# Reordering of the Vector engine's per-block one-hot and window-add work in layer 0, with fewer drain warm-up matmuls

A Trainium2 kernel in raw Bass, reviewed for correctness before it was run.

## The reference

~~~python
import numpy as np
import jax
import jax.numpy as jnp
def _softmax(x, axis=-1):
    return jax.nn.softmax(x, axis=axis)
def _gelu(x):
    return jax.nn.gelu(x, approximate=True)
def _silu(x):
    return jax.nn.silu(x)
def _sigmoid(x):
    return jax.nn.sigmoid(x)
def _layernorm(x, axis=-1, eps=1e-05):
    m = jnp.mean(x, axis=axis, keepdims=True)
    v = jnp.var(x, axis=axis, keepdims=True)
    return (x - m) / jnp.sqrt(v + eps)
def _scatter_add(tgt, idx, src, axis=0):
    return tgt.at[idx].add(src)
def _segment_sum(src, seg, n):
    return jax.ops.segment_sum(src, seg, n)
kernel_name = 'mk_gnn_resnorm_d2_gnn_r32_7a5b5e'
def setup_inputs(seed: int=0):
    np.random.seed(seed)
    _w = jnp.asarray
    def _rec_inputs():
        import jax
        import jax.numpy as jnp
        _gk = jax.random.key(seed)
        x = -8.776e-05 + 1 * jax.random.normal(jax.random.fold_in(_gk, 1), (625, 256), jnp.float32)
        _s = jax.random.randint(jax.random.fold_in(_gk, 2), (10000,), 0, 625, jnp.int32)
        _d = jax.random.randint(jax.random.fold_in(_gk, 3), (10000,), 0, 625, jnp.int32)
        _loop = jnp.arange(625, dtype=jnp.int32)
        src = jnp.concatenate([_s, _d, _loop])
        dst = jnp.concatenate([_d, _s, _loop])
        _o = jnp.argsort(dst, stable=True)
        src = src[_o]
        dst = dst[_o]
        edge_attr_256 = -8.513e-05 + 0.999844 * jax.random.normal(jax.random.fold_in(_gk, 12), (20625, 256), jnp.float32)
        edge_attr_64 = 0.000312547 + 1.00004 * jax.random.normal(jax.random.fold_in(_gk, 13), (20625, 64), jnp.float32)
        return (x, src, dst, edge_attr_256, edge_attr_64)
    x, src, dst, edge_attr_256, edge_attr_64 = _rec_inputs()
    def _L0_gnn_setup():
        import jax, jax.numpy as jnp
        import numpy as np
        N_NODES = 625
        N_EDGES = 10000
        IN_F = 256
        OUT_F = 256
        EDGE_F = 256
        def _mlp2(x, W1, b1, W2, b2):
            return jax.nn.relu(x @ W1 + b1) @ W2 + b2
        key = jax.random.key(seed)
        ks = jax.random.split(key, 12)
        def lin(k, fan_in, shape):
            bound = 1.0 / np.sqrt(fan_in)
            return jax.random.uniform(k, shape, jnp.float32, -bound, bound)
        node_feat = jax.random.normal(ks[0], (N_NODES, IN_F), jnp.float32)
        edge_feat = jax.random.normal(ks[1], (N_EDGES, EDGE_F), jnp.float32)
        src = jax.random.randint(ks[2], (N_EDGES,), 0, N_NODES, jnp.int32)
        dst = jax.random.randint(ks[3], (N_EDGES,), 0, N_NODES, jnp.int32)
        We1 = lin(ks[4], EDGE_F, (EDGE_F, 2 * EDGE_F))
        be1 = lin(ks[5], EDGE_F, (2 * EDGE_F,))
        We2 = lin(ks[6], 2 * EDGE_F, (2 * EDGE_F, IN_F))
        be2 = lin(ks[7], 2 * EDGE_F, (IN_F,))
        Wn1 = lin(ks[8], IN_F, (IN_F, 2 * IN_F))
        bn1 = lin(ks[9], IN_F, (2 * IN_F,))
        Wn2 = lin(ks[10], 2 * IN_F, (2 * IN_F, OUT_F))
        bn2 = lin(ks[11], 2 * IN_F, (OUT_F,))
        eps = jnp.zeros((1,), jnp.float32)
        return {'node_feat': node_feat, 'edge_feat': edge_feat, 'src': src, 'dst': dst, 'We1': We1, 'be1': be1, 'We2': We2, 'be2': be2, 'Wn1': Wn1, 'bn1': bn1, 'Wn2': Wn2, 'bn2': bn2, 'eps': eps}
    _L0_gnn_all = _L0_gnn_setup()
    _L0_gnn_in = {k: v for k, v in _L0_gnn_all.items() if k in ('We1', 'be1', 'We2', 'be2', 'Wn1', 'bn1', 'Wn2', 'bn2', 'eps')}
    del _L0_gnn_all
    def _L1_gnn_setup():
        import jax, jax.numpy as jnp
        import numpy as np
        N, E, H, DE = (10000, 250000, 256, 64)
        EPS = 1e-05
        def _lin_init(k, fan_in, shape):
            s = 1.0 / np.sqrt(fan_in)
            return jax.random.uniform(k, shape, jnp.float32, -s, s)
        key = jax.random.key(seed)
        ks = jax.random.split(key, 12)
        x = jax.random.normal(ks[0], (N, H), jnp.float32)
        edge_index = jax.random.randint(ks[1], (2, E), 0, N)
        edge_attr = jax.random.normal(ks[2], (E, DE), jnp.float32)
        d_in = H + DE
        W1 = _lin_init(ks[3], d_in, (d_in, H))
        b1 = _lin_init(ks[4], d_in, (H,))
        W2 = _lin_init(ks[5], H, (H, H))
        b2 = _lin_init(ks[6], H, (H,))
        Wg = _lin_init(ks[7], d_in, (d_in, H))
        bg = _lin_init(ks[8], d_in, (H,))
        gamma = jnp.ones((H,), jnp.float32)
        beta = jnp.zeros((H,), jnp.float32)
        return {'x': x, 'edge_index': edge_index, 'edge_attr': edge_attr, 'W1': W1, 'b1': b1, 'W2': W2, 'b2': b2, 'Wg': Wg, 'bg': bg, 'gamma': gamma, 'beta': beta}
    _L1_gnn_all = _L1_gnn_setup()
    _L1_gnn_in = {k: v for k, v in _L1_gnn_all.items() if k in ('W1', 'b1', 'W2', 'b2', 'Wg', 'bg', 'gamma', 'beta')}
    del _L1_gnn_all
    return {'x': x, 'src': src, 'dst': dst, 'edge_attr_256': edge_attr_256, 'edge_attr_64': edge_attr_64, 'L0_gnn_We1': _L0_gnn_in['We1'], 'L0_gnn_be1': _L0_gnn_in['be1'], 'L0_gnn_We2': _L0_gnn_in['We2'], 'L0_gnn_be2': _L0_gnn_in['be2'], 'L0_gnn_Wn1': _L0_gnn_in['Wn1'], 'L0_gnn_bn1': _L0_gnn_in['bn1'], 'L0_gnn_Wn2': _L0_gnn_in['Wn2'], 'L0_gnn_bn2': _L0_gnn_in['bn2'], 'L0_gnn_eps': _L0_gnn_in['eps'], 'L1_gnn_W1': _L1_gnn_in['W1'], 'L1_gnn_b1': _L1_gnn_in['b1'], 'L1_gnn_W2': _L1_gnn_in['W2'], 'L1_gnn_b2': _L1_gnn_in['b2'], 'L1_gnn_Wg': _L1_gnn_in['Wg'], 'L1_gnn_bg': _L1_gnn_in['bg'], 'L1_gnn_gamma': _L1_gnn_in['gamma'], 'L1_gnn_beta': _L1_gnn_in['beta']}
def reference(x, src, dst, edge_attr_256, edge_attr_64, L0_gnn_We1, L0_gnn_be1, L0_gnn_We2, L0_gnn_be2, L0_gnn_Wn1, L0_gnn_bn1, L0_gnn_Wn2, L0_gnn_bn2, L0_gnn_eps, L1_gnn_W1, L1_gnn_b1, L1_gnn_W2, L1_gnn_b2, L1_gnn_Wg, L1_gnn_bg, L1_gnn_gamma, L1_gnn_beta):
    import jax
    import jax.numpy as jnp
    def _L0_gnn_ref(node_feat, edge_feat, src, dst, We1, be1, We2, be2, Wn1, bn1, Wn2, bn2, eps):
        import jax, jax.numpy as jnp
        import numpy as np
        N_NODES = 625
        N_EDGES = 10000
        IN_F = 256
        OUT_F = 256
        EDGE_F = 256
        def _mlp2(x, W1, b1, W2, b2):
            return jax.nn.relu(x @ W1 + b1) @ W2 + b2
        e = _mlp2(edge_feat, We1, be1, We2, be2)
        msg = jax.nn.relu(node_feat[src] + e)
        out_h = jax.ops.segment_sum(msg, dst, num_segments=N_NODES)
        out = _mlp2((1.0 + eps[0]) * node_feat + out_h, Wn1, bn1, Wn2, bn2)
        return out
    def _L1_gnn_ref(x, edge_index, edge_attr, W1, b1, W2, b2, Wg, bg, gamma, beta):
        import jax, jax.numpy as jnp
        import numpy as np
        N, E, H, DE = (10000, 250000, 256, 64)
        EPS = 1e-05
        def _lin_init(k, fan_in, shape):
            s = 1.0 / np.sqrt(fan_in)
            return jax.random.uniform(k, shape, jnp.float32, -s, s)
        src, dst = (edge_index[0], edge_index[1])
        ei = jnp.concatenate([x[src], edge_attr], axis=-1)
        core = jnp.maximum(ei @ W1 + b1, 0.0) @ W2 + b2
        gate = jax.nn.sigmoid(ei @ Wg + bg)
        msg = gate * core
        agg = jax.ops.segment_sum(msg, dst, num_segments=x.shape[0])
        out = agg + x
        mu = jnp.mean(out, axis=-1, keepdims=True)
        var = jnp.var(out, axis=-1, keepdims=True)
        out = (out - mu) * jax.lax.rsqrt(var + EPS) * gamma + beta
        return out
    edge_index = jnp.stack([src, dst])
    x = _layernorm(x + _L0_gnn_ref(x, edge_attr_256, src, dst, L0_gnn_We1, L0_gnn_be1, L0_gnn_We2, L0_gnn_be2, L0_gnn_Wn1, L0_gnn_bn1, L0_gnn_Wn2, L0_gnn_bn2, L0_gnn_eps), axis=-1)
    x = _layernorm(x + _L1_gnn_ref(x, edge_index, edge_attr_64, L1_gnn_W1, L1_gnn_b1, L1_gnn_W2, L1_gnn_b2, L1_gnn_Wg, L1_gnn_bg, L1_gnn_gamma, L1_gnn_beta), axis=-1)
    return x
_drawn_inputs = setup_inputs
def setup_inputs(seed=0):
    import zlib
    import numpy as np
    out = dict(_drawn_inputs(seed))
    spreads = {'L1_gnn_gamma': (1.0, 0.2), 'L1_gnn_beta': (0.0, 0.1)}
    factors = {'L0_gnn_be1': 5.742, 'L0_gnn_bn1': 8.0, 'L0_gnn_bn2': 8.0, 'L1_gnn_bg': 6.117}
    for name, (base, spread) in spreads.items():
        noise = np.random.default_rng([zlib.crc32(name.encode()), seed]).standard_normal(out[name].shape)
        drawn = base * np.exp(spread * noise) if base else spread * noise
        out[name] = jnp.asarray(drawn.astype(out[name].dtype))
    for name, factor in factors.items():
        out[name] = (out[name] * factor).astype(out[name].dtype)
    return out
~~~

## The kernel before

This version passed the check below.

Parts that the change does not touch are left out, as marked.

~~~python
from contextlib import ExitStack
import concourse.bass as bass
from concourse import mybir
F32 = mybir.dt.float32
F32R = mybir.dt.float32r
BF16 = mybir.dt.bfloat16
I32 = mybir.dt.int32
U32 = mybir.dt.uint32
ALU = mybir.AluOpType
ACT = mybir.ActivationFunctionType
AX = mybir.AxisListType
P = 128
NODES = 625
NT = 5
NP = NODES // NT
NHALF = (320, 305)
FIN_GROUPS = ((0, 3), (3, 5))
OUT_ORDER = ((0, 0), (1, 3), (1, 4), (0, 1), (0, 2))
EDGES = 20625
BLK = 512
TPB = BLK // P
NBLK = -(-EDGES // BLK)
LAST_TILES = -(-(EDGES - (NBLK - 1) * BLK) // (2 * P)) * 2
TILES = (NBLK - 1) * TPB + LAST_TILES
FULL_TILES = EDGES // P
TAIL = EDGES - FULL_TILES * P
D = 256
KD = D // P
HID = 512
KH = HID // P
DE = 64
WIN = 64
NWIN = -(-NODES // WIN)
ACC = NODES + WIN - 1
LN_EPS = 1e-5
WARM_START, WARM_DRAIN, WARM_NODE, WARM_EDGE, WARM_SUMS = 15, 14, 10, 40, 6
PAD_DST = -100000
LAG = 5
PAIRS = (NBLK - LAG) // 2 - 1
assert LAG + 2 * PAIRS == NBLK - 2 and 2 * DE == P and TPB == 4
def run_steps(eng, step, last, first=0, pairs=PAIRS):
    for b in range(first, LAG):
        step(b, b // 2, b % 2)
    with eng.Fori(0, pairs) as i:
        step(2 * i + LAG, i + LAG // 2, LAG % 2)
        step(2 * i + LAG + 1, i + (LAG + 1) // 2, (LAG + 1) % 2)
    for b in range(LAG + 2 * pairs, last + 1):
        step(b, b // 2, b % 2)
def at_least(b, k):
    return b >= k if isinstance(b, int) else True
def inside(b):
    return 0 <= b < NBLK if isinstance(b, int) else True
def tiles_of(b):
    return LAST_TILES if isinstance(b, int) and b == NBLK - 1 else TPB
def pairs_of(b):
    return tiles_of(b) // 2
def gnn_two_layers(nc, x, xT, src, dst, dst_first, efT, eaT, We1, be1, We2, be2, Wn1, bn1, Wn2, bn2, eps,
                   W1, b1, W2, b2, Wg, bg, gamma, beta, out):
    with ExitStack() as ctx:
        def sb(name, shape, dt=F32):
            return ctx.enter_context(nc.sbuf_tensor(name, shape, dt))
        def sem(name):
            return ctx.enter_context(nc.semaphore(name))
        def two(name):
            return [sem(name + "0"), sem(name + "1")]
        xtab = nc.dram_tensor("xtab", [NODES, D], F32, kind="Internal").ap()
        ptab = nc.dram_tensor("ptab", [NODES, 2 * D], F32, kind="Internal").ap()
        we1_raw = sb("we1_raw", [P, KD, HID])
        we2_raw = sb("we2_raw", [P, KH, D])
        w2_raw = sb("w2_raw", [P, KD, D])
        wp_raw = sb("wp_raw", [P, 2 * D])
        we1 = [sb(f"we1_{n}", [P, KD, HID], F32R) for n in "hl"]
        we2 = [sb(f"we2_{n}", [P, KH, D], F32R) for n in "hl"]
        w2 = [sb(f"w2_{n}", [P, KD, D], F32R) for n in "hl"]
        wp_hi = sb("wp_hi", [P, 2 * D], F32R)
        wp = sb("wp", [P, 2 * D], F32R)
        wx = sb("wx", [P, KD, 2 * D])
        wn1 = sb("wn1", [P, KD, HID])
        wn2 = sb("wn2", [P, KH, D])
        b2pad_raw = sb("b2pad_raw", [P, D])
        b2hi = sb("b2hi", [P, D], F32R)
        b2r = sb("b2r", [P, D], F32R)
        ones_r = sb("ones_r", [P, P], F32R)
        be1c = sb("be1c", [P, KH])
        bn1c = sb("bn1c", [P, KH])
        be2b = sb("be2b", [P, D])
        bn2b = sb("bn2b", [NP, D])
        bpb = sb("bpb", [NP, 2 * D])
        ones1 = sb("ones1", [1, P])
        ones_f = sb("ones_f", [P, P])
        gamma_b = sb("gamma_b", [P, D])
        beta_b = sb("beta_b", [P, D])
        epsp1 = sb("epsp1", [P, 1])
        ident = sb("ident", [P, P])
        xn = sb("xn", [NP, NT, D])
        acc = sb("acc", [P, KD, ACC])
        hT = sb("hT", [P, KD, NODES])
        yn = sb("yn", [NP, NT, D])
        xb2 = yn
        x1 = sb("x1", [NP, NT, D])
        stats = sb("stats", [NP, NT, 6])
        mv = sb("mv", [NP, NT, 2])
        sd = sb("sd", [NP, NT])
        rstd = sb("rstd", [NP, NT])
        shift = sb("shift", [NP, NT])
        ln_eps = sb("ln_eps", [NP, 1])
        table_in = sb("table_in", [1, 1])
        src_all = sb("src_all", [P, TILES], I32)
        src_slot = sb("src_slot", [P, 2, TPB], I32)
        turn = sb("turn", [1, 1])
        dst_i = sb("dst_i", [P, TILES], I32)
        dst_f = sb("dst_f", [P, TILES])
        dst_r = sb("dst_r", [P, TILES])
        first_i = sb("first_i", [1, NBLK], I32)
        first_f = sb("first_f", [1, NBLK])
        clamp = sb("clamp", [P, TILES])
        off = sb("off", [P, 1])
        off_i = sb("off_i", [1, 1], I32)
        iota = sb("iota", [P, NWIN * WIN])
        raw = sb("raw", [P, 2, KD, BLK])
        xh = sb("xh", [P, 2, KD, BLK], F32R)
        xl = sb("xl", [P, 2, KD, BLK], F32R)
        hh = sb("hh", [P, 2, KH, BLK], F32R)
        hl = sb("hl", [P, 2, KH, BLK], F32R)
        hf = sb("hf", [P, 2, BLK])
        xg = sb("xg", [P, 2, TPB, 2 * D])
        mf_gate = sb("mf_gate", [P, 2, 2, TPB, D])
        mf = mf_gate[:, 0, :, :, :]
        gate = mf_gate[:, 1, :, :, :]
        mp = [sb(f"mp_{n}", [P, 2, TPB, D], BF16) for n in range(3)]
        r1T = xg[:, :, :, :].rearrange("p a t d -> p (a t d)")[:, 0:KH * NODES].rearrange("p (k n) -> p k n", k=KH)
        pt = mf_gate[0:NP, :, :, :, :].rearrange("p g a t d -> p (g a t d)")[:, 0:NT * 2 * D].rearrange("p (t d) -> p t d", t=NT)
        onehot = sb("onehot", [P, 2, TPB, WIN], BF16)
        bank = [ctx.enter_context(nc.psum_tensor(f"bank{i}", [P, 512], F32)) for i in range(8)]
        s_we1, s_we2, s_w2, s_wp = two("s_we1_"), sem("s_we2"), sem("s_w2"), sem("s_wp")
# ... lines 136 to 140 left out
        L = [{n: sem(f"{n}_l{k}") for n in
# ... lines 142 to 161 left out
        def _(sp):
            def load0(b, half, q):
                if at_least(b, 2):
                    sp.wait_ge(L[0]["lo_done"], b - 1)
                sp.dma_start(raw[:, q, :, 0:tiles_of(b) * P], efT[:, :, bass.ds(b * BLK, tiles_of(b) * P)]).then_inc(loaded[0][q], 16)
            def load1(b, half, q):
                if at_least(b, 2):
                    sp.wait_ge(L[1]["lo_done"], b - 1)
                else:
                    sp.wait_ge(L[0]["lo_done"], NBLK)
                sp.dma_start(raw[0:DE, q, 0, 0:tiles_of(b) * P], eaT[:, bass.ds(b * BLK, tiles_of(b) * P)]).then_inc(loaded[1][q], 16)
                sp.dma_start(raw[DE:P, q, 0, 0:tiles_of(b) * P], eaT[:, bass.ds(b * BLK, tiles_of(b) * P)]).then_inc(loaded[1][q], 16)
            load0(0, 0, 0)
            for j, cols in enumerate(we1_halves):
# ... lines 176 to 194 left out
            sp.dma_start(wn2[:, :, :], rows(Wn2, D)).then_inc(s_nodew, 16)
            sp.dma_start(hT[:, :, :], rows(xT, NODES)).then_inc(s_nodew, 16)
            sp.dma_start(bn2b[:, :], bn2.partition_broadcast(NP)).then_inc(s_nodew, 16)
            sp.dma_start(bpb[:, 0:D], b1.partition_broadcast(NP)).then_inc(s_nodew, 16)
            sp.dma_start(bpb[:, D:2 * D], bg.partition_broadcast(NP)).then_inc(s_nodew, 16)
            sp.dma_start(gamma_b[:, :], gamma.partition_broadcast(P)).then_inc(s_nodew, 16)
            sp.dma_start(beta_b[:, :], beta.partition_broadcast(P)).then_inc(s_nodew, 16)
            run_steps(sp, load0, NBLK - 1, first=4)
            load1(0, 0, 0)
            load1(1, 0, 1)
            for t in range(NT):
                sp.wait_ge(p_done, t + 1)
                sp.dma_start(ptab[t * NP:(t + 1) * NP, :], pt[:, t, :]).then_inc(s_ptab, 16)
            run_steps(sp, load1, NBLK - 1, first=2)
            for g, t in OUT_ORDER:
                sp.wait_ge(res_done[g], t - FIN_GROUPS[g][0] + 1)
# ... lines 211 to 213 left out
        def _(pool):
            pool.dma_start(first_i[:, :], dst_first).then_inc(s_idx, 16)
            pool.dma_start(dst_i[:, :], dst).then_inc(s_idx, 16)
            pool.dma_start(src_all[:, :], src).then_inc(s_src, 16)
            def slots(k, b, q):
                nc.gpsimd.tensor_copy(src_slot[:, q, 0:tiles_of(b)], src_all[:, bass.ds(b * TPB, tiles_of(b))]).then_inc(L[k]["slot_done"], 1)
            def gather(k, b, half, q, table, width):
                if at_least(b, 2):
                    pool.wait_ge(L[k]["m_done" if k == 0 else "gate_in"], 2 * (b - 1))
                    if k == 1:
                        pool.wait_ge(L[1]["h_mm"], KD * (b - 1))
                pool.wait_ge(L[k]["slot_done"], b + 1)
                nc.gpsimd.tensor_tensor(turn[:, :], iota[0:1, 0:1], iota[0:1, 0:1], ALU.subtract)
                for t in range(tiles_of(b)):
                    nc.gpsimd.indirect_dma_start(
                        xg[:, q, t, 0:width], None, table,
                        bass.IndirectOffsetOnAxis(ap=src_slot[:, q, t:t + 1].bitcast(U32), axis=0),
                    ).then_inc(gathered[k][q], 16)
                if at_least(b, 1):
                    pool.wait_ge(gathered[k][1 - q], 64 * (half + (q == 1)))
                if not isinstance(b, int) or b + 1 < NBLK:
                    slots(k, b + 1, 1 - q)
                else:
                    slots(k, 0, 1 - q)
            def lo(k, b, q, n):
# ... lines 239 to 242 left out
            def step0(b, half, q):
                gather(0, b, half, q, xtab, D)
                if not isinstance(b, int) or b + 2 < NBLK:
                    lo(0, b + 2, q, KD)
            pool.wait_ge(L[0]["lo_done"], 1)
            lo(0, 1, 1, KD)
            nc.gpsimd.iota(iota[:, :], [[1, NWIN * WIN]], base=0, channel_multiplier=0,
                           allow_small_or_imprecise_dtypes=True).then_inc(pool_const, 1)
            nc.gpsimd.memset(b2pad_raw[:, :], 0.0).then_inc(pool_const, 1)
# ... lines 252 to 265 left out
            def step1(b, half, q):
                if not isinstance(b, int) or b + 1 < NBLK:
                    gather(1, b + 1, half + (q == 1), 1 - q, ptab, 2 * D)
                if inside(b - 2):
                    part2_last(b - 2, q)
                if not isinstance(b, int) or b + 1 < NBLK:
                    lo(1, b + 1, 1 - q, 1)
            pool.wait_ge(gathered[0][0], all_gathered(NBLK - 1, (NBLK - 1) // 2))
# ... lines 274 to 285 left out
        def _(act):
            def hi(k, b, half, q, n):
                act.wait_ge(loaded[k][q], (16 if k == 0 else 32) * (half + 1))
                if at_least(b, 2):
                    act.wait_ge(L[k]["h_mm" if k == 0 else "u_mm"], (b - 1) * (KH if k == 0 else 2))
                    act.wait_ge(L[k]["lo_done"], b - 1)
                elif k == 1:
# ... lines 293 to 316 left out
            def part0(k, b, q, c):
# ... lines 318 to 323 left out
                nc.scalar.activation(mp[0][:, q, tiles, :], mf[:, q, tiles, :],
                                     ACT.Relu if k == 0 else ACT.Copy).then_inc(L[k]["mp0_done"], 1)
            def part1(k, b, q, c):
                tiles = slice(2 * c, 2 * c + 2)
                act.wait_ge(L[k]["rest_done"], 2 * b + c + 1)
                nc.scalar.activation(mp[1][:, q, tiles, :], mf[:, q, tiles, :], ACT.Copy).then_inc(L[k]["mp1_done"], 1)
            def step0(b, half, q):
                second = inside(b - 2) and pairs_of(b - 2) == 2
                if second:
                    part0(0, b - 2, q, 1)
# ... lines 334 to 340 left out
                if inside(b - 1):
                    part0(0, b - 1, 1 - q, 0)
                if not isinstance(b, int) or b + 2 < NBLK:
                    hi(0, b + 2, half + 1, q, KD)
                if inside(b - 1):
# ... lines 346 to 383 left out
            def step1(b, half, q):
                if inside(b):
                    rh(b, q, 0)
                if inside(b - 2) and pairs_of(b - 2) == 2:
                    part1(1, b - 2, q, 1)
                if inside(b):
                    rh(b, q, 1)
                if not isinstance(b, int) or b + 1 < NBLK:
                    hi(1, b + 1, half + (q == 1), 1 - q, 1)
                if inside(b - 1):
# ... lines 394 to 401 left out
            for n in range(2 * len(FIN_GROUPS)):
                first, end = FIN_GROUPS[n % len(FIN_GROUPS)]
                root(NT + n + 1, slice(first, end))
            act.wait_ge(shift_done, 1)
            for t in range(*FIN_GROUPS[0]):
# ... lines 407 to 409 left out
        def _(pe):
            def scatter(k, b, q, gen):
                S = L[k]
                pe.wait_ge(S["mp2_done"], 2 * b + pairs_of(b))
                if k == 1:
                    pe.wait_ge(S["mp2_pool"], b + 1)
                for w in range(NWIN if gen else 1):
                    n = NWIN * b + w if gen else b
                    u = w % 2 if gen else q
                    pe.wait_ge(S["oh_done"], n + 1)
                    if at_least(b, 2) or w >= 2 or (gen and at_least(b, 1)):
                        pe.wait_ge(S["acc_done"], n - 1)
                    for f in range(KD):
                        for t in range(tiles_of(b)):
                            for part, m in enumerate(mp):
                                mm = nc.tensor.matmul(bank[6 + u][:, f * WIN:(f + 1) * WIN], m[:, q, t, f * P:(f + 1) * P],
                                                      onehot[:, u, t, :], start=(t == 0 and part == 0),
                                                      stop=(t == tiles_of(b) - 1 and part == len(mp) - 1))
                    mm.then_inc(S["summed" if w == (NWIN - 1 if gen else 0) else "window_mm"], 1)
            def h_mm(b, q, chunks=range(KH)):
                pe.wait_ge(L[0]["hi_done"], b + 1)
# ... lines 431 to 440 left out
            def z_mm(b, q):
                if not at_least(b, 1):
                    pe.wait_ge(hi_w, 3)
                    pe.wait_ge(lo_w, 3)
# ... lines 445 to 454 left out
            def layer0(gen):
                def step(b, half, q):
                    if inside(b):
                        h_mm(b, q)
                    if inside(b - 1):
                        z_mm(b - 1, 1 - q)
                    if not inside(b - 1):
                        keep_warm(WARM_DRAIN, bank[0])
                    if inside(b - 2):
                        scatter(0, b - 2, q, gen)
                run_steps(pe, step, NBLK + 1, first=1)
            def keep_warm(n, spare=bank[7]):
                for _ in range(n):
                    nc.tensor.matmul(spare[:, 0:P], ones_f[:, :], ones_f[:, :], start=True, stop=True)
            pe.wait_ge(prep, 1)
            keep_warm(WARM_START)
            pe.wait_ge(hi_w, 1)
            pe.wait_ge(lo_w, 1)
# ... lines 473 to 482 left out
            pe.wait_ge(flag_ready, 1)
            outside = pe.value_load(off_i[0:1, 0:1], min_val=0, max_val=1)
            with pe.If(outside < 1):
                layer0(False)
            with pe.Else():
                layer0(True)
            keep_warm(WARM_NODE, bank[0])
            pe.wait_ge(s_nodew, 16 * 10)
            for c in range(2):
# ... lines 492 to 500 left out
            def n2(t):
                pe.wait_ge(r1_done, KH if (t + 1) * NP <= NHALF[0] else 2 * KH)
                if t >= 2:
                    pe.wait_ge(y_done, t - 1)
# ... lines 505 to 554 left out
            def u_mm(b, q):
                if not at_least(b, 1):
                    pe.wait_ge(L[1]["hi_done"], b + 1)
                    pe.wait_ge(L[1]["lo_done"], b + 1)
# ... lines 559 to 567 left out
            def c_tile(b, q, t):
                c = t // 2
                if t == 0:
                    pe.wait_ge(L[1]["rl_done"], KD * (b + 1))
                if t % 2 == 0 and at_least(b, 1):
                    pe.wait_ge(L[1]["m_done"], 2 * (b - 1) + c + 1)
                passes = [(ones_r[:, :], b2r[:, :])]
                passes += [(v[:, q, k, t * P:(t + 1) * P], w2[w][:, k, :]) for k in range(KD) for v, w in ((hh, 0), (hh, 1), (hl, 0))]
                for n, (lhs, rhs) in enumerate(passes):
                    mm = nc.tensor.matmul(bank[4 + c][:, (t % 2) * D:(t % 2 + 1) * D], lhs, rhs, start=(n == 0), stop=(n == len(passes) - 1))
                if t % 2:
                    mm.then_inc(L[1]["z_mm"], 1)
            def layer1(gen):
                def step(b, half, q):
                    if not at_least(b, 1):
                        u_mm(b, q)
                        th_mm(b, half, q)
                    elif inside(b):
                        th_mm(b, half, q)
                        u_mm(b, q)
                    if inside(b - 1):
                        for t in range(tiles_of(b - 1)):
                            c_tile(b - 1, 1 - q, t)
                    if not inside(b - 1) and at_least(b, 1):
                        keep_warm(WARM_DRAIN, bank[0])
                    if inside(b - 2):
                        scatter(1, b - 2, q, gen)
                run_steps(pe, step, NBLK + 1)
            pe.wait_ge(hi_w, 6)
            pe.wait_ge(lo_w, 6)
            keep_warm(WARM_EDGE)
            with pe.If(outside < 1):
                layer1(False)
            with pe.Else():
                layer1(True)
            keep_warm(WARM_SUMS, bank[0])
            pe.wait_ge(L[1]["all_summed"], 1)
            for t in range(NT):
                for k in range(KD):
                    mm = nc.tensor.transpose(bank[t][0:NP, k * P:(k + 1) * P], acc[:, k, t * NP:(t + 1) * NP], ident[:, :])
                mm.then_inc(fin_mm, 1)
        @block.vector
        def _(dve):
            nprep = [0]
            def p_step(ins):
                nprep[0] += 1
                ins.then_inc(prep, 1)
                dve.wait_ge(prep, nprep[0])
            nc.vector.memset(ones_f[:, :], 1.0)
            nc.vector.memset(ln_eps[:, :], LN_EPS)
            p_step(nc.vector.memset(ones1[:, :], 1.0))
            dve.wait_ge(L[0]["hi_done"], 1)
            nc.vector.tensor_tensor(xl[:, 0, :, :], raw[:, 0, :, :], xh[:, 0, :, :].bitcast(F32), ALU.subtract).then_inc(L[0]["lo_done"], 1)
            for j, cols in enumerate(we1_halves):
                dve.wait_ge(hi_w, j + 1)
                nc.vector.tensor_tensor(we1[1][:, :, cols], we1_raw[:, :, cols], we1[0][:, :, cols].bitcast(F32), ALU.subtract).then_inc(lo_w, 1)
            dve.wait_ge(s_idx, 32)
            p_step(nc.vector.tensor_copy(first_f[:, :], first_i[:, :]))
            p_step(nc.vector.tensor_copy(dst_f[:, :], dst_i[:, :]))
            dve.wait_ge(base_ps, 1)
            full = (NBLK - 1) * TPB
            nc.vector.tensor_tensor(dst_r[:, 0:full].rearrange("p (b t) -> p b t", t=TPB),
                                    dst_f[:, 0:full].rearrange("p (b t) -> p b t", t=TPB),
                                    bank[6][:, 0:NBLK - 1].rearrange("p (b o) -> p b o", o=1).broadcast_to([P, NBLK - 1, TPB]), ALU.subtract)
            p_step(nc.vector.tensor_tensor(dst_r[:, full:TILES], dst_f[:, full:TILES],
                                           bank[6][:, NBLK - 1:NBLK].broadcast_to([P, LAST_TILES]), ALU.subtract))
            p_step(nc.vector.tensor_scalar(clamp[:, :], dst_r[:, :], 0.0, float(WIN - 1), ALU.max, ALU.min))
            p_step(nc.vector.tensor_tensor(clamp[:, :], clamp[:, :], dst_r[:, :], ALU.not_equal))
            p_step(nc.vector.tensor_reduce(off[:, :], clamp[:, 0:FULL_TILES], AX.X, ALU.add))
            p_step(nc.vector.tensor_tensor(off[0:TAIL, :], off[0:TAIL, :], clamp[0:TAIL, FULL_TILES:FULL_TILES + 1], ALU.add))
            dve.wait_ge(s_x, 32)
            for t in range(NT):
                nc.vector.tensor_tensor(xb2[:, t, :], xn[:, t, :], be2b[0:NP, :], ALU.add).then_inc(xb2_ready, 1)
            dve.wait_ge(off_ps, 1)
            nc.vector.tensor_scalar(off_i[:, :], bank[7][0:1, 0:1], 1.0, None, ALU.min).then_inc(flag_ready, 1)
            dve.wait_ge(hi_w, 3)
            nc.vector.tensor_tensor(we2[1][:, :, :], we2_raw[:, :, :], we2[0][:, :, :].bitcast(F32), ALU.subtract).then_inc(lo_w, 1)
            def window_multiplied(S, b, gen, w):
                if w == (NWIN - 1 if gen else 0):
                    dve.wait_ge(S["summed"], b + 1)
                else:
                    dve.wait_ge(S["window_mm"], (NWIN - 1) * b + w + 1)
            def one_hot(k, b, q, gen, w=0):
                S = L[k]
                nt = tiles_of(b)
                u = w % 2 if gen else q
                if gen and w >= 2:
                    window_multiplied(S, b, gen, w - 2)
                elif gen and at_least(b, 1):
                    window_multiplied(S, b - 1, gen, NWIN - 2 + w)
                elif at_least(b, 2) and not gen:
                    window_multiplied(S, b - 2, gen, 0)
                which = dst_f if gen else dst_r
                nc.vector.tensor_tensor(
                    onehot[:, u, 0:nt, :],
                    iota[:, w * WIN:(w + 1) * WIN].rearrange("p (o w) -> p o w", o=1).broadcast_to([P, nt, WIN]),
                    which[:, bass.ds(b * TPB, nt)].rearrange("p (t o) -> p t o", o=1).broadcast_to([P, nt, WIN]),
                    ALU.is_equal).then_inc(S["oh_done"], 1)
            def add_window(k, b, q, gen, w=0):
                S = L[k]
                n = NWIN * b + w if gen else b
                u = w % 2 if gen else q
                window_multiplied(S, b, gen, w)
                if w >= 1 or at_least(b, 1):
                    dve.wait_ge(S["acc_done"], n)
                elif k == 0:
                    dve.wait_ge(acc_zero, 1)
                else:
                    dve.wait_ge(xt_done, NT)
                first = w * WIN if gen else dve.value_load(first_i[0:1, bass.ds(b, 1)], min_val=0, max_val=NODES - 1)
                width = min(WIN, ACC - w * WIN) if gen else WIN
                where = acc[:, :, first:first + width] if gen else acc[:, :, bass.ds(first, WIN)]
                nc.vector.tensor_tensor(
                    where, where, bank[6 + u][:, 0:KD * WIN].rearrange("p (f w) -> p f w", f=KD)[:, :, 0:width],
                    ALU.add).then_inc(S["acc_done"], 1)
            def scatter_all(k, b, q):
                for w in range(NWIN):
                    one_hot(k, b, q, True, w)
                    add_window(k, b, q, True, w)
            def hl_chunk(b, q, m):
                e = tiles_of(b) * P
                dve.wait_ge(L[0]["h_evac"], KH * b + m + 1)
                if at_least(b, 2):
                    dve.wait_ge(L[0]["z_mm"], 2 * (b - 1))
                nc.vector.tensor_tensor(hl[:, q, m, 0:e], hf[:, m % 2, 0:e], hh[:, q, m, 0:e].bitcast(F32), ALU.subtract).then_inc(L[0]["hl_done"], 1)
            def m0(b, half, q, c):
                dve.wait_ge(L[0]["z_mm"], 2 * b + c + 1)
                if c == 0:
                    dve.wait_ge(gathered[0][q], all_gathered(b, half))
                nc.vector.tensor_tensor(mf[:, q, 2 * c:2 * c + 2, :], bank[4 + c][:, :].rearrange("p (t d) -> p t d", t=2),
                                        xg[:, q, 2 * c:2 * c + 2, 0:D], ALU.add).then_inc(L[0]["m_done"], 1)
            def rest(k, b, q, c):
                tiles = slice(2 * c, 2 * c + 2)
                dve.wait_ge(L[k]["mp0_done"], 2 * b + c + 1)
                m = mf[:, q, tiles, :]
                if k == 0:
                    ins = nc.vector.scalar_tensor_tensor(out=m, in0=m, scalar=0.0, in1=mp[0][:, q, tiles, :], op0=ALU.max, op1=ALU.subtract)
                else:
                    ins = nc.vector.tensor_tensor(m, m, mp[0][:, q, tiles, :], ALU.subtract)
                ins.then_inc(L[k]["rest_done"], 1)
            def part2(k, b, q, c):
                tiles = slice(2 * c, 2 * c + 2)
                dve.wait_ge(L[k]["mp1_done"], 2 * b + c + 1)
                if k == 1 and c == pairs_of(b) - 1:
                    tiles = slice(2 * c, 2 * c + 1)
                nc.vector.tensor_tensor(mp[2][:, q, tiles, :], mf[:, q, tiles, :], mp[1][:, q, tiles, :],
                                        ALU.subtract).then_inc(L[k]["mp2_done"], 1)
            def layer0(gen):
                def step(b, half, q):
                    second = inside(b - 2) and pairs_of(b - 2) == 2
                    if second:
                        rest(0, b - 2, q, 1)
                    if inside(b - 2) and not gen:
                        one_hot(0, b - 2, q, gen)
                    if inside(b):
                        hl_chunk(b, q, 0)
                    if second:
                        part2(0, b - 2, q, 1)
                    if inside(b):
                        for m in range(1, KH):
                            hl_chunk(b, q, m)
                    if inside(b - 1):
                        hb = half - (q == 0)
                        m0(b - 1, hb, 1 - q, 0)
                        rest(0, b - 1, 1 - q, 0)
                        if pairs_of(b - 1) == 2:
                            m0(b - 1, hb, 1 - q, 1)
                        part2(0, b - 1, 1 - q, 0)
                    if inside(b - 2):
                        if gen:
                            scatter_all(0, b - 2, q)
                        else:
                            add_window(0, b - 2, q, gen)
                run_steps(dve, step, NBLK + 1, first=1)
                dve.wait_ge(L[0]["acc_done"], NBLK * (NWIN if gen else 1))
            for m in range(KH):
                hl_chunk(0, 0, m)
            dve.wait_ge(s_small, 48)
            nc.vector.tensor_scalar(epsp1[:, :], epsp1[:, :], 1.0, None, ALU.add).then_inc(dve_const, 1)
            dve.wait_ge(flag_ready, 1)
            outside = dve.value_load(off_i[0:1, 0:1], min_val=0, max_val=1)
            with dve.If(outside < 1):
                layer0(False)
            with dve.Else():
                layer0(True)
            dve.wait_ge(s_nodew, 16 * 10)
            dve.wait_ge(dve_const, 1)
            for c in range(2):
                cols = slice(node_starts[c], node_starts[c] + NHALF[c])
                nc.vector.scalar_tensor_tensor(out=hT[:, :, cols], in0=hT[:, :, cols], scalar=epsp1[:, 0:1], in1=acc[:, :, cols],
                                               op0=ALU.mult, op1=ALU.add).then_inc(h0_ready, 1)
            for t in range(NT):
                nc.vector.tensor_tensor(xn[:, t, :], xn[:, t, :], bn2b[:, :], ALU.add).then_inc(xbn2_done, 1)
            dve.wait_ge(hi_w, 6)
            nc.vector.tensor_tensor(w2[1][:, :, :], w2_raw[:, :, :], w2[0][:, :, :].bitcast(F32), ALU.subtract).then_inc(lo_w, 1)
            nc.vector.tensor_copy(wp[0:DE, :], wp_hi[0:DE, :].bitcast(F32))
            nc.vector.tensor_tensor(wp[DE:P, :], wp_raw[DE:P, :], wp_hi[DE:P, :].bitcast(F32), ALU.subtract).then_inc(lo_w, 1)
            nc.vector.tensor_copy(ones_r[:, :], ones_f[:, :])
            nc.vector.memset(b2r[:, :].bitcast(F32), 0.0).then_inc(b2z, 1)
            dve.wait_ge(b2z, 1)
            nc.vector.tensor_copy(b2r[0:32, :], b2hi[0:32, :].bitcast(F32))
            nc.vector.tensor_tensor(b2r[32:64, :], b2pad_raw[32:64, :], b2hi[32:64, :].bitcast(F32), ALU.subtract).then_inc(lo_w, 1)
            nln = [0]
            def link(ins):
                nln[0] += 1
                ins.then_inc(lnstep, 1)
                dve.wait_ge(lnstep, nln[0])
            def layernorm1(t):
                tile = slice(t, t + 1)
                dve.wait_ge(n2_mm, t + 1)
                ins = nc.vector.tensor_tensor(yn[:, t, :], bank[4 + t % 2][0:NP, 0:D], xn[:, t, :], ALU.add)
                ins.then_inc(y_done, 1)
                dve.wait_ge(y_done, t + 1)
                link(nc.vector.bn_stats(stats[:, t, :], yn[:, t, :]))
                nc.vector.bn_aggr(mv[:, t, :], stats[:, t, :]).then_inc(ln, 1)
                dve.wait_ge(sq, t + 1)
                link(nc.vector.reciprocal(rstd[:, tile], sd[:, tile]))
                nc.vector.tensor_scalar(x1[:, t, :], yn[:, t, :], mv[:, t, 0:1], rstd[:, tile], ALU.subtract, ALU.mult).then_inc(x1_done, 1)
            def products_out(t):
                dve.wait_ge(p_mm, t + 1)
                nc.vector.tensor_tensor(pt[:, t, :], bank[2 + t % 2][0:NP, :], bpb[:, :], ALU.add).then_inc(p_done, 1)
            dve.wait_ge(xbn2_done, NT)
            for t in range(NT - 1):
                layernorm1(t)
            products_out(0)
            layernorm1(NT - 1)
            for t in range(1, NT):
                products_out(t)
            def gate_sum(b, half, q, c):
                dve.wait_ge(L[1]["u_mm"], 2 * b + c + 1)
                if c == 0:
                    dve.wait_ge(gathered[1][q], all_gathered(b, half))
                nc.vector.tensor_tensor(gate[:, q, 2 * c:2 * c + 2, :], bank[2 + c][:, :].rearrange("p (t d) -> p t d", t=2),
                                        xg[:, q, 2 * c:2 * c + 2, D:2 * D], ALU.add).then_inc(L[1]["gate_in"], 1)
            def rl(b, q, k):
                dve.wait_ge(L[1]["rh_done"], KD * b + k + 1)
                if at_least(b, 2):
                    dve.wait_ge(L[1]["z_mm"], 2 * (b - 1))
                e = tiles_of(b) * P
                nc.vector.scalar_tensor_tensor(out=hl[:, q, k, 0:e], in0=bank[k][:, 0:e], scalar=0.0, in1=hh[:, q, k, 0:e].bitcast(F32),
                                               op0=ALU.max, op1=ALU.subtract).then_inc(L[1]["rl_done"], 1)
            def m1(b, q, c):
                dve.wait_ge(L[1]["z_mm"], 2 * b + c + 1)
                dve.wait_ge(L[1]["gate_done"], b + 1)
                if at_least(b, 2):
                    dve.wait_ge(L[1]["mp2_pool"], b - 1)
                nc.vector.tensor_tensor(mf[:, q, 2 * c:2 * c + 2, :], bank[4 + c][:, :].rearrange("p (t d) -> p t d", t=2),
                                        gate[:, q, 2 * c:2 * c + 2, :], ALU.mult).then_inc(L[1]["m_done"], 1)
            def layer1(gen):
                def step(b, half, q):
                    if inside(b):
                        rl(b, q, 0)
                    if inside(b - 2) and pairs_of(b - 2) == 2:
                        part2(1, b - 2, q, 1)
                    if inside(b):
                        rl(b, q, 1)
                        gate_sum(b, half, q, 0)
                        if pairs_of(b) == 2:
                            gate_sum(b, half, q, 1)
                    if inside(b - 1):
                        m1(b - 1, 1 - q, 0)
                        if pairs_of(b - 1) == 2:
                            m1(b - 1, 1 - q, 1)
                        if not gen:
                            one_hot(1, b - 1, 1 - q, gen)
                        rest(1, b - 1, 1 - q, 0)
                    if inside(b - 3) and not gen:
                        add_window(1, b - 3, 1 - q, gen)
                    if inside(b - 1):
                        if pairs_of(b - 1) == 2:
                            rest(1, b - 1, 1 - q, 1)
                        part2(1, b - 1, 1 - q, 0)
                    if inside(b - 2) and gen:
                        scatter_all(1, b - 2, q)
                run_steps(dve, step, NBLK + 2)
# ... lines 843 to 847 left out
            def moments(tiles, value):
# ... lines 849 to 853 left out
                ins.then_inc(ln, 1)
            groups = [range(first, end) for first, end in FIN_GROUPS]
            for tiles in groups:
                dve.wait_ge(fin_mm, tiles[-1] + 1)
# ... lines 858 to 883 left out
def kernel(**inputs):
# ... lines 885 to 909 left out
    aps = [nc.dram_tensor(k, v.shape, mybir.dt.from_np(v.dtype), kind="ExternalInput").ap() for k, v in arrays.items()]
    aps.append(nc.dram_tensor("out_0", (NODES, D), F32, kind="ExternalOutput").ap())
# ... lines 912 to 915 left out
~~~

## The change

The change takes work off the Vector engine's critical path near the scatter. In layer 0's fast path the one-hot matrix of a block is built one pipeline step earlier, before that block's messages are summed, so TensorE finds it ready when the last message part arrives. The window's start index is loaded into a register before the semaphore waits, which hides the load's latency. The number of dummy matmuls that keep TensorE warm while the pipeline drains is trimmed from 14 to 12.

~~~diff
--- before.py
+++ after.py
@@ -32,9 +32,9 @@
 WIN = 64
 NWIN = -(-NODES // WIN)
 ACC = NODES + WIN - 1
 LN_EPS = 1e-5
-WARM_START, WARM_DRAIN, WARM_NODE, WARM_EDGE, WARM_SUMS = 15, 14, 10, 40, 6
+WARM_START, WARM_DRAIN, WARM_NODE, WARM_EDGE, WARM_SUMS = 15, 12, 10, 40, 6
 PAD_DST = -100000
 LAG = 5
 PAIRS = (NBLK - LAG) // 2 - 1
 assert LAG + 2 * PAIRS == NBLK - 2 and 2 * DE == P and TPB == 4
@@ -666,16 +666,16 @@
             def add_window(k, b, q, gen, w=0):
                 S = L[k]
                 n = NWIN * b + w if gen else b
                 u = w % 2 if gen else q
+                first = w * WIN if gen else dve.value_load(first_i[0:1, bass.ds(b, 1)], min_val=0, max_val=NODES - 1)
                 window_multiplied(S, b, gen, w)
                 if w >= 1 or at_least(b, 1):
                     dve.wait_ge(S["acc_done"], n)
                 elif k == 0:
                     dve.wait_ge(acc_zero, 1)
                 else:
                     dve.wait_ge(xt_done, NT)
-                first = w * WIN if gen else dve.value_load(first_i[0:1, bass.ds(b, 1)], min_val=0, max_val=NODES - 1)
                 width = min(WIN, ACC - w * WIN) if gen else WIN
                 where = acc[:, :, first:first + width] if gen else acc[:, :, bass.ds(first, WIN)]
                 nc.vector.tensor_tensor(
                     where, where, bank[6 + u][:, 0:KD * WIN].rearrange("p (f w) -> p f w", f=KD)[:, :, 0:width],
@@ -716,10 +716,8 @@
                 def step(b, half, q):
                     second = inside(b - 2) and pairs_of(b - 2) == 2
                     if second:
                         rest(0, b - 2, q, 1)
-                    if inside(b - 2) and not gen:
-                        one_hot(0, b - 2, q, gen)
                     if inside(b):
                         hl_chunk(b, q, 0)
                     if second:
                         part2(0, b - 2, q, 1)
@@ -727,8 +725,10 @@
                         for m in range(1, KH):
                             hl_chunk(b, q, m)
                     if inside(b - 1):
                         hb = half - (q == 0)
+                        if not gen:
+                            one_hot(0, b - 1, 1 - q, gen)
                         m0(b - 1, hb, 1 - q, 0)
                         rest(0, b - 1, 1 - q, 0)
                         if pairs_of(b - 1) == 2:
                             m0(b - 1, hb, 1 - q, 1)
~~~

## The check

The check is the build for the chip, then a run in the instruction-level simulator with its race detector on. The run must end, and the outputs must be finite and agree with the reference within bounds. The ways it can end:

A. it passes
B. a data race: two accesses to the same memory (SBUF, PSUM or DRAM) that nothing orders, a PSUM bank conflict among them
C. a semaphore race: a wait that different increments can meet, or an increment or clear that is not ordered with a wait and can change what the wait sees
D. deadlock or hang: instructions wait on each other for ever, whether the build finds the cycle, the simulator stops, or the run times out
E. NaN or inf turns up in an output or on the way
F. wrong values: finite, but they differ from the reference by more than the check allows
G. a read of memory that was never written or still holds another tile's data, or an access out of bounds
H. the build refuses the kernel: no space, an operand or instruction that the hardware rules do not allow, or a check of the builder such as low-precision accumulation
I. the chip stops the program with an error

## The review, before the run

**Coverage and indices.** The old `one_hot(0, b - 2, q, gen)` ran at steps 2..NBLK+1. The new `one_hot(0, b - 1, 1 - q, gen)` runs at steps 1..NBLK. With NBLK = 41, blocks 0..40 are each built once, in order. In the `Fori` body, b = 2i+5 has q = 1, so block 2i+4 takes slot 0, which is right. At b = 41, `tiles_of(40)` is LAST_TILES = 2, which is also right.

**onehot slots.** `one_hot(b-1)` writes slot 1-q, last read by `scatter(b-3)`. `window_multiplied(S, b - 2, gen, 0)`, with its own b equal to the step's b-1, waits for `summed >= b-2`, so scatter(b-3) has finished. scatter(b-2) reads the other slot. Safe.

**Deadlock.** scatter(b-3) runs in PE step b-1. It needs `mp2_done` from part2(b-3), whose second half is in DVE step b-1. It also needs `oh_done >= b-2` from DVE step b-2, and `acc_done >= b-4`. All are issued before the new wait. While block b exists, `hl_chunk(b, …)` already waits on h_mm(b), which PE issues after scatter(b-3). At b = 41, scatter(38) depends only on earlier DVE work. No cycle.

**oh_done and banks 6/7.** `oh_done` may now run one ahead of scatter. The waits are `>=` and DVE is the sole incrementer, so this is harmless. PE's rewrite of bank 6+u is held by `pe.wait_ge(S["acc_done"], n - 1)`, not by `oh_done`. The `mp` reads are held by `mp2_done`.

**value_load.** `first_i` is written only by a DMA counted in `s_idx`, and DVE waited for 32 long before. Raising the load above the waits adds no writer. The register is merely live a little longer.

**WARM_DRAIN.** Two fewer dummy matmuls go to bank 0 in the last drain step of each layer. Nothing counts them. Numerics are unchanged.

**What `one_hot` reads on its first trip.** It reads `dst_r` and `iota`. `dst_r` is DVE's own, closed by `p_step`. `iota` is written by GpSimd: `nc.gpsimd.iota(iota[:, :], …).then_inc(pool_const, 1)`. No `pool_const` wait appears in the DVE code up to this point, which is shown in full, so the order has to be transitive.

In the old code it was. one_hot(0) ran in step 2, after m0(0) in step 1 had executed `dve.wait_ge(gathered[0][q], …)`. GpSimd issues those gathers after the iota.

Now one_hot(0) runs in step 1, just before m0(0), so that wait has not happened yet. DVE's waits before it are `prep`, `hi_done` 1, `hi_w` up to 3, `s_idx`, `base_ps`, `s_x`, `off_ps`, `s_small`, `flag_ready` and `h_evac` up to 8. The only visible link to GpSimd compute is h_evac(1) ← h_mm(1) ← GpSimd's `lo(0, 1, 1, KD)`. That instruction stands before the iota in GpSimd's program, so its completion says nothing about the iota. For b = 0, `one_hot` has no wait of its own. `acc_zero` is first awaited in add_window at step 2.

In time the iota almost surely finishes first. h_mm(1), four evacuations and four `hl_chunk`s separate lo(0,1) from the read. Values and NaN are therefore unlikely symptoms, but a happens-before detector would still see an unordered write and read of `iota`.

An omitted line could rescue it. If SP waits on `pool_const` (for instance before loading `b2pad_raw`) ahead of load0(2), then ScalarE's hi(0,2) would carry the order into h_evac(1). b2 belongs to layer 1, so that load is more likely placed late.

Least trusted place: `one_hot(0, b - 1, 1 - q, gen)` at b = 1, reading `iota` ahead of the first `gathered` wait.

A 0.33, B 0.57, C 0.02, D 0.03, E 0.01, F 0.01, G 0.02, H 0.01, I 0.00

Forecast: B

## The result

The version failed with a data race.

~~~text
RaceCondition: Single-core race (core 0)
READ(iota) without proper synchronization with prior op WRITE(iota) which is Pool instruction #10, but this READ is only synchronized with Pool instructions through #9.
Prior Instruction I-195 :  PL Iota out=[dt.float32@iota_set:[[640, 128], [1, 640]]] pattern=[[1, 640]] base=0 channel_multiplier=0  update:S[pool_const]++1
Current Instruction I-9422 : DVE TensorTensor out=[dt.bfloat16@onehot_set:[[512, 128], [1, 256]]] in=[dt.float32@iota_set:[[640, 128], [0, 4], [1, 64]], dt.float32@dst_r_set:[[162, 128], [1, 4], [0, 64]]] op=AluOpType.is_equal  update:S[oh_done_l0]++1
~~~

## The repair

A later version passed the same check. Against the failing version:

~~~diff
--- before.py
+++ after.py
@@ -738,18 +738,19 @@
                             scatter_all(0, b - 2, q)
                         else:
                             add_window(0, b - 2, q, gen)
                 run_steps(dve, step, NBLK + 1, first=1)
                 dve.wait_ge(L[0]["acc_done"], NBLK * (NWIN if gen else 1))
             for m in range(KH):
                 hl_chunk(0, 0, m)
             dve.wait_ge(s_small, 48)
             nc.vector.tensor_scalar(epsp1[:, :], epsp1[:, :], 1.0, None, ALU.add).then_inc(dve_const, 1)
+            dve.wait_ge(pool_const, 1)
             dve.wait_ge(flag_ready, 1)
             outside = dve.value_load(off_i[0:1, 0:1], min_val=0, max_val=1)
             with dve.If(outside < 1):
                 layer0(False)
             with dve.Else():
                 layer0(True)
             dve.wait_ge(s_nodew, 16 * 10)
             dve.wait_ge(dve_const, 1)
             for c in range(2):
~~~

## Why

The fault is the new place of one call. In layer 0's fast path, `one_hot(0, b - 1, 1 - q, gen)` now stands before `m0(b - 1, hb, 1 - q, 0)`, one step earlier than the old `one_hot(0, b - 2, q, gen)`.

The call reads `iota`, which GpSimd writes with `nc.gpsimd.iota(iota[:, :], …).then_inc(pool_const, 1)`. The Vector code up to this point contains no wait on `pool_const`, so the order had to come through some other wait.

Before the change it did. Vector's layer 0 begins with `run_steps(dve, step, NBLK + 1, first=1)`.
- Step 1 ran `m0(0, …)`, which for `c == 0` executes `dve.wait_ge(gathered[0][q], all_gathered(b, half))`.
- Step 2 ran the first one-hot.

GpSimd's `gather` itself reads `iota` in the `turn` subtraction before it issues the indirect DMAs. Before that it waits on `slot_done`, raised by a GpSimd `tensor_copy` that stands after the iota in GpSimd's program, so a completed gather covers the iota. Vector's wait on `gathered` is the visible link, and the earlier version passed.

After the change, step b = 1 runs as follows:
- `rest` and the old `one_hot` place contribute nothing, since b - 2 is negative.
- `hl_chunk(1, 1, m)` runs for m = 0..3, with waits on `h_evac` up to 4·1 + 3 + 1 = 8.
- `one_hot(0, 0, 0, False)` runs. For block 0, every `window_multiplied` branch in it is skipped, so it waits for nothing.
- Only then does `m0(0, …)` wait on `gathered`.

In the code shown, the `h_evac` waits bring in GpSimd's progress only through block 1's low parts, `lo(0, 1, 1, KD)`. That call stands directly before the iota. The message has this shape: the iota is "Pool instruction #10", and the read "is only synchronized with Pool instructions through #9".

The instruction is identifiable from its operands. It updates `oh_done_l0`. It reads `dst_r_set` as 4 tiles, while the general path would read `dst_f`. No offset is printed on `onehot_set` or `dst_r_set`, which fits block 0 in slot 0.

The repair is one line, `dve.wait_ge(pool_const, 1)`, ahead of `dve.wait_ge(flag_ready, 1)` and the branch. The iota is the first instruction shown to raise `pool_const`, with the `b2pad_raw` memset second, so a count of 1 stands for the iota. The wait precedes every one-hot in either arm. It is a real semaphore edge from writer to reader, so it cures the race; it does not merely silence the check.

The repaired version keeps the moved `one_hot`, the hoisted `dve.value_load` and `WARM_DRAIN` of 12, and it passes. The hoisted load and the drain count have no part in the fault. The check found no other fault in the move once the wait existed. In the general arm the wait is not needed by this argument, because `scatter_all` first runs in step 2, after the `gathered` wait.

The evidence does not settle which exact GpSimd instruction is #9, because the body of `lo` and other lines are left out. Moving `one_hot` after `m0(b - 1, hb, 1 - q, 0)` should also restore the order; not run.

## On a chip

It could do harm: the Trainium skill's architecture overview says the engines run independently and that unsynchronised access to the same memory is a real hazard, so a late iota could give block 0 a wrong one-hot matrix and wrong node sums. By the code, TensorE, ScalarE and Vector work for block 1 lies between `lo(0, 1, 1, KD)` and the read, so the iota would probably be finished in time. Nothing shown measures that margin.

## The review in hindsight

The review was right, in both letter and place. The deciding step was to ask what orders the inputs of the moved call on its first trip, rather than only its output slots. It noted that block 0's `one_hot` has no wait of its own. It listed Vector's waits up to step 1 and traced `h_evac` back to `lo(0, 1, 1, KD)`, which "stands before the iota in GpSimd's program". The message's #9 and #10 have that shape.

One step was stated without its support: "GpSimd issues those gathers after the iota". The wait on `slot_done` inside `gather`, raised by a GpSimd `tensor_copy` after the iota, would have backed the order.

The chance left for a pass rested on omitted lines that might have carried the order. The run shows that none did.

## What to carry to other kernels

When an instruction is moved earlier, list every operand it reads, constants included, and find the wait that covers each one at the new place, on the first trip as well as on later ones. An order that came from a neighbour's wait on another semaphore can be lost when the reader is moved ahead of that wait. A wait reached through another engine's progress covers at most that engine's instructions up to the one that raised the semaphore, so check on which side of it the writer stands. For a constant made by another engine, check for a wait before the loop on the semaphore that its writer raises, as in the passing repair.
